# A change to a kernel

A Trainium2 kernel in raw Bass. Each change is traced through the code before it is run; then its result is given, and at the end why.

## The inputs

From the reference program:

~~~python
kernel_name = 'mk_adaln_d2_jaxref_r4_48ee40'
~~~

The reference program's inputs, by name, type and shape:

~~~text
L0_attn_x: float32 [4, 1024, 256]
L0_attn_w_qkv: float32 [768, 256]
L0_attn_w_conv1: float32 [256]
L0_ffn_Wr: float32 [48, 256]
L0_ffn_W1: float32 [48, 4, 256, 256]
L0_ffn_b1: float32 [48, 4, 256]
L0_ffn_W2: float32 [48, 4, 256, 64]
L0_ffn_b2: float32 [48, 4, 64]
L0_c: float32 [4, 256]
L0_wmod: float32 [256, 1536]
L1_attn_Wq: float32 [256, 16, 64]
L1_attn_Wk: float32 [256, 16, 64]
L1_attn_Wv: float32 [256, 16, 64]
L1_attn_Wo: float32 [16, 64, 256]
L1_attn_proj: float32 [64, 64]
L1_attn_W1: float32 [256, 1024]
L1_attn_b1: float32 [1024]
L1_attn_W2: float32 [1024, 256]
L1_attn_b2: float32 [256]
L1_attn_ln1_g: float32 [256]
L1_attn_ln1_b: float32 [256]
L1_attn_ln2_g: float32 [256]
L1_attn_ln2_b: float32 [256]
L1_ffn_W1: float32 [256, 1024]
L1_ffn_b1: float32 [1024]
L1_ffn_quantum_phases: float32 [1024]
L1_ffn_quantum_weights_real: float32 [1024]
L1_ffn_quantum_weights_imag: float32 [1024]
L1_ffn_W2: float32 [1024, 256]
L1_ffn_b2: float32 [256]
L1_c: float32 [4, 256]
L1_wmod: float32 [256, 1536]
~~~

## The kernel

This version passes the check below. Parts that the changes do not touch are left out, as marked.

~~~python
from contextlib import ExitStack
import concourse.bass as bass
from concourse import mybir
ALU = mybir.AluOpType
ACT = mybir.ActivationFunctionType
AX = mybir.AxisListType
F32 = mybir.dt.float32
F32R = mybir.dt.float32r
I32 = mybir.dt.int32
U32 = mybir.dt.uint32
P = 128
B, N, D = 4, 1024, 256
T = B * N
NT = T // P
TB = N // P
KD = D // P
G = 4
GT = G * P
NG = NT // G
E, S, M = 48, 4, 256
KS = D // S
CAP = int(1.5 * T / E)
# ... lines 23 to 26 left out
CF = DFF // P
# ... lines 28 to 37 left out
    def __init__(self, eng, sem, base=0):
        self.eng, self.sem, self.base, self.n = eng, sem, base, 0
# ... lines 40 to 54 left out
    def sb(self, name, shape, dt=F32):
        return self.ctx.enter_context(self.nc.sbuf_tensor(name, shape, dt))
    def ps(self, name, shape, dt=F32):
        return self.ctx.enter_context(self.nc.psum_tensor(name, shape, dt))
    def sem(self, name):
        handle = self.nc.alloc_semaphore(name=name)
        self.signals.append(handle)
        return handle
# ... lines 63 to 66 left out
def layer_norm_stats(v, mv_spare, st, mv, var, tiles, x_tile, eps, var_ready):
    for j in range(tiles):
        v.mark(v.eng.bn_stats(st[:, j, :], x_tile(j)))
    v.sync()
    v.eng.memset(mv_spare[:], 0.0)
    for j in range(tiles):
        v.mark(v.eng.bn_aggr(mv[:, j, :], st[:, j, :]))
    v.sync()
    v.eng.tensor_scalar(var[:, 0:tiles], mv[:, 0:tiles, 1], eps, None, ALU.add).then_inc(var_ready, 1)
def rsqrt_rows(pool, rstd, var, minus_half, tiles, rstd_ready):
    pool.tensor_tensor(rstd[:, 0:tiles], var[:, 0:tiles], minus_half[:, 0:tiles], ALU.pow).then_inc(rstd_ready, 1)
SHIFT_A, GAIN_A, SHIFT_B, GAIN_B = range(4)
FIRST_TILES, SECOND_TILES, FRONT_UPDATES = 2 * TB, 3 * TB // 2, 2 * G
def front(nc, mk, g, a):
    with ExitStack() as ctx:
# ... lines 82 to 92 left out
        st, mv, var, rstd = t.sb("st0", [P, TB, 6]), t.sb("mv0", [P, NT, 2]), t.sb("var0", [P, NT]), t.sb("rstd0", [P, NT])
# ... lines 94 to 102 left out
        gain, shift = g.modT[:, GAIN_A], g.modT[:, SHIFT_A]
# ... lines 104 to 121 left out
        x_turned, xT_ready, dots_done, var_ready, rstd_ready = (mk.sem("x_turned"), mk.sem("f_xT_ready"), mk.sem("dots_done"), mk.sem("f_var"),
# ... lines 123 to 136 left out
        own = mk.sem("front_dve")
        with nc.Block() as block:
# ... lines 139 to 163 left out
            def _(act):
# ... lines 165 to 169 left out
                act.activation(c_exp[:].rearrange("p l k b -> p (l k b)"), C_T, ACT.Exp, scale=-1.0).then_inc(c_exped, 1)
                act.wait_ge(w_turned, 1)
                for i in range(2):
                    act.activation(wT[:, i], wide[:, 2 * i:2 * i + 2, :], ACT.Copy).then_inc(w_copied, 1)
                for u in range(KD * FIRST_TILES // G):
                    n, k = u // KD, u % KD
                    act.wait_ge(x_turned, u + 1)
                    act.activation(xT[:, k, n * GT:(n + 1) * GT], ring[:, u % 2, :], ACT.Copy).then_inc(xT_ready, 1)
                def rows_of(l):
                    act.wait_ge(rows_done, l + 1)
                    act.activation(rows[:, l].rearrange("b s d -> b (s d)"), ring[0:B].rearrange("b i n -> b (i n)"), ACT.Copy).then_inc(rows_copied, 1)
                rows_of(0)
                act.wait_ge(mix_done, 1)
                act.activation(mix[:], mix_ps[0:B, 0:D], ACT.Copy).then_inc(mix_copied, 1)
# ... lines 184 to 186 left out
                act.activation(keys[:], wide[0:B, 0, :], ACT.Exp, bias=small[:, 1:2], accum_out=small[:, 2:3]).then_inc(keys_exp, 1)
# ... lines 188 to 191 left out
                act.activation(mix[:], mix_ps[0:B, 0:D], ACT.Copy).then_inc(mix_copied, 1)
                act.wait_ge(small_in, 32)
            @block.gpsimd
            def _(pool):
# ... lines 196 to 208 left out
                for b in range(B):
                    tiles = slice(b * TB, (b + 1) * TB)
                    pool.wait_ge(var_ready, b + 1)
                    rsqrt_rows(pool, rstd[:, tiles], var[:, tiles], g.minus_half, TB, rstd_ready)
# ... lines 213 to 229 left out
            def _(dve):
                v = Steps(dve, own)
                def statistics(b):
                    tiles = slice(b * TB, (b + 1) * TB)
                    dve.wait_ge(x_in[b], 16)
                    layer_norm_stats(v, g.spare, st, mv[:, tiles], var[:, tiles], TB, lambda j: g.x[:, b * TB + j, :], LN_EPS, var_ready)
# ... lines 236 to 258 left out
                def token_dots(products, done, tiles):
                    v(dve.tensor_tensor(by_batch(moved[:]), by_batch(mv[:, :, 0]), per_tile(sums[:, 0:B]), ALU.mult))
                    dve.wait_ge(done, 1)
                    v(dve.tensor_copy(dot[:, 0:tiles], products))
                    v(dve.tensor_tensor(moved[:], dot[:], moved[:], ALU.subtract))
                    v(dve.tensor_tensor(moved[:], moved[:], rstd[:], ALU.mult))
# ... lines 265 to 275 left out
                v.mark(dve.tensor_tensor(probe[:, :, B:2 * B], shift, every, ALU.mult))
# ... lines 277 to 279 left out
                for b in range(B):
                    statistics(b)
# ... lines 282 to 286 left out
                dve.wait_ge(rstd_ready, B)
                token_dots(DOT, dots_done, FIRST_TILES)
                v(dve.tensor_tensor(by_batch(pair[:, 1, :]), by_batch(moved[:]), per_tile(sums[:, B:2 * B]), ALU.add))
                v(dve.tensor_tensor(coef[:], pair[:, 1, :], rstd[:], ALU.mult))
                mask()
                dve.sem_inc(coef_ready, 1)
                v(dve.tensor_tensor(pair[:, 0, :], coef[:], mv[:, :, 0], ALU.mult))
                dve.sem_inc(pair_ready, 1)
                row_sums()
                v(dve.tensor_tensor(g.tok[:], pair[:, 1, :], pair[:, 1, :], ALU.subtract))
# ... lines 297 to 299 left out
                v(dve.scalar_tensor_tensor(offset[:], shift, float(D) ** -0.5, per_half(totals[:, B:2 * B]), ALU.mult, ALU.mult))
                dve.wait_ge(mix_turned, 1)
                v(dve.tensor_tensor(mixT[:], halves(MIX), per_half(totals[:, 0:B]), ALU.subtract))
# ... lines 303 to 318 left out
                v.mark(dve.tensor_tensor(probe[:, :, B:2 * B], shift, halves(VALUE), ALU.mult))
# ... lines 320 to 338 left out
                v(dve.tensor_tensor(coef[:], pair[:, 1, :], rstd[:], ALU.mult))
                mask()
                dve.sem_inc(coef2_ready, 1)
                v(dve.tensor_tensor(pair[:, 0, :], coef[:], mv[:, :, 0], ALU.mult))
# ... lines 343 to 350 left out
                v.mark(dve.tensor_tensor(offset[:], shift, per_half(totals[:, B:2 * B]), ALU.mult))
                dve.wait_ge(mix_turned, 2)
                v(dve.tensor_tensor(mixT[:], halves(MIX2), per_half(totals[:, 0:B]), ALU.subtract))
# ... lines 354 to 366 left out
                for j in range(FRONT_UPDATES):
# ... lines 368 to 473 left out
                pe.wait_ge(attn_ready, 1)
                for k in range(KD):
                    last = pe.transpose(ATTN[:, k * B:(k + 1) * B], keys[:, k * P:(k + 1) * P], g.ident[0:B, 0:B])
                last.then_inc(attn_turned, 1)
                mod_rows(1, 2)
                pe.wait_ge(attnT_ready, 1)
                for i in range(KD):
                    for k in range(KD):
                        last = pe.matmul(VALUE[:, i * B:(i + 1) * B], wqkv[:, 4 + k, i * P:(i + 1) * P], attnT[:, k, :],
                                         start=(k == 0), stop=(k == KD - 1))
                last.then_inc(value_probe_done, 1)
                pe.wait_ge(value_probed, 1)
                sum_of(SUM2, [probe[:, k, :] for k in range(KD)]).then_inc(sum2_done, 1)
                wide_probe(2, SECOND_TILES // TB)
                dots(DOT2, range(SECOND_TILES)).then_inc(dots2_done, 1)
                pe.wait_ge(peak_ready, 1)
                pe.transpose(PEAK_T, peak[:], g.ident[:]).then_inc(peak_turned, 1)
                pe.wait_ge(diag_ready, 1)
                pe.matmul(PEAKS, g.ones[0:B, :], peak_diag[:], start=True, stop=True).then_inc(peaks_done, 1)
                pe.wait_ge(rows_copied, 2)
                modulation((SB,), ring[:, 0, 0:KD * B])
                pe.wait_ge(coef2_ready, 1)
                pe.wait_ge(pair2_ready, 1)
                sum_of(ALL2, [pair[:].rearrange("p i n -> p (i n)")]).then_inc(all2_done, 1)
                mix_rows(2, mix2_done)
                turn_mix(2, MIX2)
                modulation((CB,), ring[:, 0, KD * B:2 * KD * B]).then_inc(modT_b_done, 1)
                pe.wait_ge(spread_ready, 1)
                for b in range(B):
                    for k in range(KD):
                        last = pe.matmul(wide[:, b, :], spread[:, k, b, :], wT[:, 1, k, :], start=(k == 0), stop=(k == KD - 1))
                    if b == 1:
                        last.then_inc(first_done, 1)
                last.then_inc(value_done, 1)
        mk.clear_signals()
RING = 8
BACK_AFTER = 1
TOP = 8
PHASES = 3
EP = E // PHASES
LISTS = P // EP
AHEAD, STARTS, ROUND_SLOTS, COUNTS_AT = 8, (0, 0, 12), (0, 4, 8), (0, 8, 24)
HALF = P // 2
FOLD_SLOT, ELU_SLOT, WAVE_SLOT = 3, 5, 7
def expert_choice(nc, mk, g, a):
    with ExitStack() as ctx:
        t = Maker(nc, ctx)
        w1 = t.sb("w1", [P, RING, S, KD, M])
        w2 = t.sb("w2", [P, RING, S, KD, KS])
        b2_rows, b2T = t.sb("b2_rows", [E, D]), t.sb("b2T", [P, KD, E])
        b1T = t.sb("b1T", [P, E * S, KD])
        index = t.sb("index", [P, E], U32)
        weight = t.sb("weight", [P, E])
        lists = t.sb("lists", [P, PHASES, GT])
        h_dram = nc.dram_tensor("h_dram", (T, D), F32, kind="Internal").ap()
        sums = g.expert_sums
        w_in = [mk.sem(f"w_in{q}") for q in range(RING)]
        mod = g.modb[:].rearrange("p b (s d) -> p b s d", s=6)
        def load_expert(eng, e, q):
            eng.dma_start(w1[:, q], a["L0_ffn_W1"][bass.ds(e, 1)].rearrange("a s (p k) m -> p (a s) k m", k=KD)).then_inc(w_in[q], 16)
            eng.dma_start(w2[:, q], a["L0_ffn_W2"][bass.ds(e, 1)].rearrange("a s (p k) n -> p (a s) k n", k=KD)).then_inc(w_in[q], 16)
        lists_in = [mk.sem("lists_in0"), mk.sem("lists_in1")]
        proj2 = t.sb("proj2", [MF, 2, DH])
        flat = lambda q: w1[:, q].rearrange("p s k m -> p (s k m)")
        w_raw = [flat(FOLD_SLOT + i).rearrange("p (k n) -> p k n", k=KD) for i in range(2)]
        w_elu = [flat(ELU_SLOT).rearrange("p (k n) -> p k n", k=KD), flat(ELU_SLOT + 1).rearrange("p (c n) -> p c n", c=CF)]
        w_wave = flat(WAVE_SLOT).rearrange("p (k n) -> p k n", k=KD)
        proj_in, fold_in, elu_w_in, wave_w_in = mk.sem("proj_in"), [mk.sem("fold_in0"), mk.sem("fold_in1")], mk.sem("elu_w_in"), mk.sem("wave_w_in")
        with ExitStack() as c3:
            t = Maker(nc, c3)
            stage = t.sb("logits_rows", [E, 2, GT])
# ... lines 545 to 554 stand in the diff
                                                             mk.sem("ec_wrT_copied"))
            h_out = [mk.sem("ec_h_out0"), mk.sem("ec_h_out1")]
            with nc.Block() as block:
# ... lines 558 to 564 stand in the diff
                        sp.dma_start(proj2[:, k, :], a["L1_attn_proj"]).then_inc(proj_in, 16)
                    for n in range(NG):
                        sp.wait_ge(h_ready, n + 1)
                        sp.dma_start(h_dram[n * GT:(n + 1) * GT, :].rearrange("(t p) d -> p t d", p=P), hg[:, n % 2]).then_inc(h_out[n % 2], 16)
                        if n >= 2:
                            spread(n - 2)
                    spread(NG - 2)
                    spread(NG - 1)
                    for k in range(2):
# ... lines 574 to 584 stand in the diff
                    def update(n):
                        for j in range(n * G, (n + 1) * G):
                            row = g.x[:, j, :]
                            v.mark(dve.scalar_tensor_tensor(row, g.gated[:, n // 2, :], g.tok[:, j:j + 1], row, ALU.mult, ALU.add))
                        v.sync()
                    def statistics(n):
# ... lines 591 to 625 stand in the diff
                            act.wait_ge(logits_done, n - 1)
                        for k in range(KD):
                            last = act.activation(hT[:, n % 2, k, :], tp[:, n % 2, k, :], ACT.Identity,
                                                  scale=g.modT[:, GAIN_B, k, n // 2:n // 2 + 1], bias=g.modT[:, SHIFT_B, k, n // 2:n // 2 + 1])
                        last.then_inc(hT_ready, 1)
                    def load_ahead(n):
                        if n < 2:
                            act.dma_start(w_raw[n], a[("L1_attn_Wk", "L1_attn_Wq")[n]].rearrange("(k p) h d -> p k (h d)", p=P)).then_inc(fold_in[n], 16)
                        if n == 2:
                            act.dma_start(w_elu[0], a["L1_attn_W1"].rearrange("(k p) n -> p k n", p=P)).then_inc(elu_w_in, 16)
                        if n == 3:
                            act.dma_start(w_elu[1], a["L1_attn_W2"].rearrange("(c p) n -> p c n", p=P)).then_inc(elu_w_in, 16)
                        if n == 4:
                            act.dma_start(w_wave, a["L1_ffn_W1"].rearrange("(k p) n -> p k n", p=P)).then_inc(wave_w_in, 16)
                    def rows(n):
                        act.wait_ge(back_done, n + 1)
                        if n >= 2:
                            act.wait_ge(h_out[n % 2], 16 * (n // 2))
                        act.activation(hg[:, n % 2], back[:], ACT.Copy).then_inc(h_ready, 1)
                    act.wait_ge(wrT_done, 1)
                    act.activation(wrT[:], lp[:, 0, 0:KD * E].rearrange("p (k e) -> p k e", k=KD), ACT.Copy).then_inc(wrT_copied, 1)
                    act.activation(b1T[:].rearrange("p (i r) k -> p k i r", i=2),
# ... lines 648 to 658 stand in the diff
                    for k in range(KD):
                        pe.transpose(lp[:, 0, k * E:(k + 1) * E], g.wr[:, k * P:(k + 1) * P], g.ident[0:E, 0:E])
                        for i in range(2):
                            last = pe.transpose(tp[:, 1, 0, (2 * k + i) * 2 * E:(2 * k + i + 1) * 2 * E],
                                                g.b1_rows[:, i, k::KD], g.ident[0:2 * E, 0:2 * E])
                    last.then_inc(wrT_done, 1)
                    pe.wait_ge(wrT_copied, 2)
                    def half_logits(n, c):
                        last = pe.matmul(lp[0:E, n % 2, :], wrT[:, c, :], hT[:, n % 2, c, :], start=(c == 0), stop=(c == KD - 1))
                        if c == KD - 1:
                            last.then_inc(logits_done, 1)
                    for n in range(NG):
                        pe.wait_ge(z_ready, n + 1)
                        if n >= 2:
                            pe.wait_ge(hT_ready, n - 1)
                        for c in range(KD):
                            for j in range(G):
                                last = pe.transpose(tp[:, n % 2, c, j * P:(j + 1) * P], z[:, n % 2, j, c * P:(c + 1) * P], g.ident[:])
                        last.then_inc(turned, 1)
                        if n:
                            half_logits(n - 1, 1)
                        pe.wait_ge(hT_ready, n + 1)
                        if n:
                            pe.wait_ge(h_ready, n)
                        for j in range(G):
                            for c in range(KD):
                                last = pe.transpose(back[:, j, c * P:(c + 1) * P], hT[:, n % 2, c, j * P:(j + 1) * P], g.ident[:])
                        last.then_inc(back_done, 1)
                        if n >= 2:
                            pe.wait_ge(logits_out, n - 1)
                        half_logits(n, 0)
                    half_logits(NG - 1, 1)
        with ExitStack() as c2:
            t = Maker(nc, c2)
            XG, LEAD = 8, 5
            slot = t.sb("slot", [P, XG, 1], U32)
            xg = t.sb("xg", [P, XG, D])
            xT = t.sb("xT", [P, 2, KD, P])
            act_h = t.sb("act_h", [P, 2, S * KD, P])
            y, yT = t.sb("y", [P, 2, D]), t.sb("yT", [P, 2, KD, P])
            x_ps = t.ps("x_ps", [P, 2, D])
            h_ps = t.ps("h_ps", [P, 2, S * KD, P])
            yT_ps, y_ps = t.ps("yT_ps", [P, KD, P]), t.ps("y_ps", [P, D])
            pick_ps = t.ps("pick_ps", [P, 2, 2 * P])
            fold_ps = h_ps[:].rearrange("p q c n -> p (q c n)")
            top, at, at_f = t.sb("top", [P, CAP]), t.sb("at", [P, CAP], U32), t.sb("at_f", [P, CAP])
            picks, topT, order, kept = t.sb("picks", [P, 2, HALF]), t.sb("topT", [P, HALF]), t.sb("order", [HALF, 2, P]), t.sb("kept", [HALF, P])
            edge_row, edge, stat, pos = t.sb("edge_row", [EP, 2]), t.sb("edge", [P, 2]), t.sb("stat", [P, 3]), t.sb("pos", [P, 7])
            off, shifts, bits_u, bits = t.sb("off", [P, 1], U32), t.sb("shifts", [P, 7], U32), t.sb("bits_u", [P, 7], U32), t.sb("bits", [P, 2, 7])
            rows_i, sign_i, sign = t.sb("rows_i", [P, 1], I32), t.sb("sign_i", [P, 1], I32), t.sb("list_sign", [P, 1])
            ranks_i, ranks, keep, ex = t.sb("ranks_i", [P, P], I32), t.sb("ranks", [P, P]), t.sb("keep", [P, P]), t.sb("top_ex", [P, P])
            moved = t.sb("moved_list", [P, 2, P])
            moved_w = t.sb("moved_weights", [P, 2, P])
            same, before, by_expert = t.sb("same", [P, P]), t.sb("before", [P, P]), t.sb("by_expert", [P, EP])
            total, by_total, inv = t.sb("list_total", [P, 1]), t.sb("by_total", [P, EP]), t.sb("inv_total", [P, EP])
            w_turned = t.sb("w_turned", [P, CH, D])
            features = t.sb("features", [P, P])
            w2_part = t.sb("w2_part", [P, D])
            of_pair = lambda ap, i: ap.rearrange("p (q i e) -> p i q e", i=2, e=EP)[:, i]
            GB_, DB_, N_, REM, OFF, ROOM, TAKEN = range(7)
            xg_in = [mk.sem(f"xg_in{q}") for q in range(XG)]
            slot_set, turned, xT_ready, up_done, gelu_done, down_done, y_ready = (
                mk.sem("slot_set"), mk.sem("xg_turned"), mk.sem("xT_ready"), mk.sem("up_done"),
                mk.sem("gelu_done"), mk.sem("down_done"), mk.sem("y_ready"))
            added = [mk.sem("added_even"), mk.sem("added_odd")]
            carried, y_free, y_biased, y_back = mk.sem("pool_carried"), mk.sem("y_free"), mk.sem("y_biased"), mk.sem("y_back")
            b2_in = mk.sem("b2_in")
            mod_in, cols_in, w2_summed = mk.sem("mod1_in"), mk.sem("cols_in"), mk.sem("w2_summed")
            fold_turned, fold_copied, fold_done, fold_ready, blank = (
                mk.sem("fold_turned"), mk.sem("fold_copied"), mk.sem("fold_done"), mk.sem("fold_ready"), mk.sem("features_blank"))
            fold_out = [mk.sem("fold_out0"), mk.sem("fold_out1")]
            elu_consts, wave_consts, consts_out = mk.sem("elu_consts"), mk.sem("wave_consts_done"), mk.sem("consts_out")
            own, same_ready, tables = mk.sem("top_dve"), mk.sem("same_ready"), mk.sem("pick_tables")
# ... lines 732 to 737 left out
            with nc.Block() as block:
                @block.sync
                def _(sp):
# ... lines 741 to 761 left out
                    for e in range(E - RING):
# ... lines 763 to 766 left out
                def _(pool):
# ... lines 768 to 771 left out
                    def gather(e):
                        if e % EP == 0:
                            pool.wait_ge(indexed, e // EP + 1)
                        if e >= XG:
                            pool.wait_ge(turned, e - XG + 1)
# ... lines 777 to 781 left out
                    steps = iter(range(1, 3 * E))
# ... lines 783 to 809 left out
                    for e in range(E):
                        scatter(e)
                        if e + LEAD < E:
# ... lines 813 to 816 left out
                    for done in added:
                        pool.wait_ge(done, 16 * (E // 2))
                @block.scalar
                def _(act):
                    def x_copy(e):
                        act.wait_ge(turned, e + 1)
                        act.activation(xT[:, e % 2], x_ps[:, e % 2, :].rearrange("p (k n) -> p k n", k=KD), ACT.Copy).then_inc(xT_ready, 1)
                    def gelu(e):
                        act.wait_ge(up_done, e + 1)
                        for s in range(S):
                            for c in range(KD):
                                last = act.activation(act_h[:, e % 2, s * KD + c, :], h_ps[:, e % 2, s * KD + c, :], ACT.Gelu,
                                                      bias=b1T[:, e * S + s, c:c + 1])
                        last.then_inc(gelu_done, 1)
                    def weigh(e):
                        act.wait_ge(y_back, e + 1)
                        act.wait_ge(y_free, e + 1)
                        act.activation(y[:, e % 2, :], y_ps[:], ACT.Copy, scale=weight[:, e:e + 1]).then_inc(y_ready, 1)
                    def exps(p):
                        act.wait_ge(edge_ready, p + 1)
                        act.activation(ex[:], top[:], ACT.Exp, bias=edge[:, 1:2]).then_inc(top_exp, 1)
                    act.wait_ge(fold_turned, 1)
                    act.wait_ge(blank, 1)
                    for i in range(2):
                        rows = slice(i * DH, (i + 1) * DH)
                        last = act.activation(features[rows, i * MF:(i + 1) * MF], fold_ps[rows, 0:MF], ACT.Copy, scale=DN)
                    last.then_inc(fold_copied, 1)
                    for i in range(2):
                        act.wait_ge(fold_turned, i + 2)
                        act.activation(w_turned[:].rearrange("p c d -> p (c d)"), fold_ps, ACT.Copy).then_inc(fold_copied, 1)
                        act.wait_ge(fold_done, i + 1)
                        act.activation(w_raw[i].rearrange("p k n -> p (k n)"), fold_ps, ACT.Copy).then_inc(fold_ready, 1)
# ... lines 849 to 851 left out
                    act.activation(g.elu_const[:], fold_ps[:, 0:CF], ACT.Copy)
                    act.activation(g.w2_sum[:], fold_ps[:, 512:512 + D], ACT.Copy)
                    act.wait_ge(wave_consts, 1)
                    act.activation(b2T[:], fold_ps[:, 1536:1536 + KD * E].rearrange("p (k e) -> p k e", k=KD), ACT.Copy)
                    act.activation(g.wave_const[:].rearrange("p c b -> p (c b)"), fold_ps[:, 1024:1024 + CF * B], ACT.Copy).then_inc(consts_out, 1)
# ... lines 857 to 862 left out
                    for e in range(E):
                        if e + 1 < E:
                            gelu(e + 1)
                        weigh(e)
                        if e + 3 < E:
# ... lines 868 to 873 left out
                def _(dve):
                    v = Steps(dve, own)
# ... lines 876 to 985 left out
                    for done in lists_in:
                        dve.wait_ge(done, 16 * PHASES * (NG // 2))
# ... lines 988 to 1003 left out
                    for e in range(E):
                        add(e)
                        for p in range(1, PHASES):
# ... lines 1007 to 1037 left out
                def _(pe):
# ... lines 1039 to 1068 left out
                    def turn(e):
# ... lines 1070 to 1072 left out
                        last.then_inc(turned, 1)
# ... lines 1074 to 1135 left out
                    for k in range(KD):
                        last = pe.transpose(fold_ps[:, 1536 + k * E:1536 + (k + 1) * E], b2_rows[:, k * P:(k + 1) * P], g.ident[0:E, 0:E])
# ... lines 1138 to 1150 left out
                    for e in range(E):
                        if e + 1 < E:
                            up(e + 1)
                        if e + 2 < E:
                            turn(e + 2)
                        for p in range(1, PHASES):
# ... lines 1157 to 1173 left out
                    for e in (E - 2, E - 1):
                        back(e)
        mk.clear_signals()
KV_RING = 3
# ... lines 1178 to 1206 left out
def performer_keys(nc, mk, g, a, f):
    use, order = key_ring_order()
    with ExitStack() as ctx:
# ... lines 1210 to 1217 left out
        st, mv, var, rstd = t.sb("k_st", [P, G, 6]), t.sb("k_mv", [P, G, 2]), t.sb("k_var", [P, G]), t.sb("k_rstd", [P, G])
# ... lines 1219 to 1225 left out
        var_ready, rstd_ready, h_ready, h_out = mk.sem("k_var_ready"), mk.sem("k_rstd_ready"), mk.sem("k_h_ready"), [mk.sem(f"k_h_out{i}") for i in range(KV_RING)]
        turned, turn_high, turn_low = mk.sem("k_turned"), mk.sem("k_turn_high"), mk.sem("k_turn_low")
# ... lines 1228 to 1233 left out
        own, next_in, rows_in = mk.sem("k_dve"), mk.sem("qw_in"), mk.sem("q_rows_in")
        freed = {"turn": turn_low, "key": squared, "dash": shifted, "total": total_used}
        with nc.Block() as block:
# ... lines 1237 to 1267 left out
            def _(pool):
                def power(n):
                    pool.wait_ge(var_ready, n + 1)
                    rsqrt_rows(pool, rstd, var, g.minus_half, G, rstd_ready)
# ... lines 1272 to 1293 left out
            def _(dve):
                v = Steps(dve, own)
# ... lines 1296 to 1305 left out
                def statistics(n):
                    tile = lambda j: g.x[:, n * G + j, :]
                    layer_norm_stats(v, g.spare, st, mv, var, G, tile, LN_EPS, var_ready)
                def rows(n):
                    dve.wait_ge(rstd_ready, n + 1)
                    h = hk[:, n % KV_RING]
                    for j in range(G):
                        v.mark(dve.tensor_scalar(h[:, j, :], g.x[:, n * G + j, :], mv[:, j, 0:1], rstd[:, j:j + 1], ALU.subtract, ALU.mult))
# ... lines 1314 to 1317 left out
                def turned_low(n):
                    dve.wait_ge(turn_high, n + 1)
                    part = [x[:, n % 2] for x in hT]
                    dve.tensor_tensor(part[1], slot(use["turn", n]).rearrange("p (k n) -> p k n", k=KD), part[0].bitcast(F32),
                                      ALU.subtract).then_inc(turn_low, 1)
                def weights_low(i, source):
                    dve.wait_ge(w_high, i + 1)
                    dve.tensor_tensor(w[i % 2][1][:], source[i % 2], w[i % 2][0][:].bitcast(F32), ALU.subtract).then_inc(w_low, 1)
# ... lines 1326 to 1328 left out
                def shift(i):
# ... lines 1330 to 1334 left out
                    dve.tensor_tensor(dash[:, n % 2, j, :].rearrange("p (h m) -> p h m", h=H), ps.rearrange("p (h m) -> p h m", h=H),
                                      half_diag[:, j, :].unsqueeze(2).to_broadcast([P, H, MF]), ALU.subtract).then_inc(shifted, 1)
# ... lines 1337 to 1341 left out
                def refer(n):
# ... lines 1343 to 1350 left out
                    else:
                        v(dve.tensor_copy(neg_peak[:], so_far))
                        v(dve.tensor_tensor(so_far, so_far, g.pool_max[:], ALU.max))
                        v(dve.tensor_tensor(ratio[:], neg_peak[:], so_far, ALU.subtract))
# ... lines 1355 to 1377 left out
                statistics(0)
# ... lines 1379 to 1384 left out
                statistics(1)
                rows(1)
                for n in range(-1, NG):
# ... lines 1388 to 1396 left out
                    for j in range(G):
                        i = (n + 1) * G + j
                        diag(i)
                        shift(i)
                        if n >= 0 and n + 2 < NG:
                            if j == 0:
                                both_sums(n + 2)
                            if j == 1:
                                join(n + 2)
                                statistics(n + 2)
# ... lines 1407 to 1413 left out
            def _(act):
                def turned_high(n):
                    act.wait_ge(turned, n + 1)
                    for k in range(KD):
                        out, rows = hT[0][:, n % 2, k, :], slot(use["turn", n])[:, k * GT:(k + 1) * GT]
                        if n < NG:
                            last = act.activation(out, rows, ACT.Copy, accum_out=f.h_sum[:, n, k:k + 1])
                        else:
                            last = act.activation(out, rows, ACT.Copy)
                    last.then_inc(turn_high, 1)
                def square(i):
# ... lines 1425 to 1427 left out
                    act.activation(squares[:, i % 2, :], slot(use["key", i]), ACT.Square, scale=0.5 ** 0.5 * DN).then_inc(squared, 1)
                def exps(n, first, last):
# ... lines 1430 to 1433 left out
                    for j in range(first, last):
                        e = dash[:, n % 2, j, :]
                        act.activation(e, e, ACT.Exp, bias=neg_peak[:]).then_inc(exp_done, 1)
                act.wait_ge(w_in, 32)
                for i in range(2):
                    act.activation(w[i][0][:], raw[i], ACT.Copy).then_inc(w_high, 1)
# ... lines 1440 to 1451 left out
                for i in range(2):
                    act.wait_ge(w_low, 2)
                    act.activation(w[i][0][:], next_raw[i], ACT.Copy).then_inc(w_high, 1)
            @block.tensor
            def _(pe):
# ... lines 1457 to 1460 left out
                def turn(n):
# ... lines 1462 to 1471 left out
                    last.then_inc(turned, 1)
# ... lines 1473 to 1535 left out
def performer_queries(nc, mk, g, a, f):
    use, order = query_ring_order()
    with ExitStack() as ctx:
# ... lines 1539 to 1554 left out
        turned, turn_high, turn_low = mk.sem("q_turned"), mk.sem("q_turn_high"), mk.sem("q_turn_low")
# ... lines 1556 to 1562 left out
        own, gate_in = mk.sem("q_dve"), mk.sem("gate_in")
# ... lines 1564 to 1571 left out
        with nc.Block() as block:
# ... lines 1573 to 1597 left out
            def _(pool):
# ... lines 1599 to 1604 left out
                for i in range(2):
                    pool.wait_ge(rows_var, i + 1)
                    rsqrt_rows(pool, nf.rstd, nf.var, g.minus_half, G, rows_rstd)
            @block.vector
            def _(dve):
                v = Steps(dve, own)
                def turned_low(n):
                    part = [x[:, n % 2] for x in hT]
                    dve.wait_ge(turn_high, n)
                    dve.tensor_tensor(part[1], slot(use["turn", n]).rearrange("p (k n) -> p k n", k=KD), part[0].bitcast(F32),
                                      ALU.subtract).then_inc(turn_low, 1)
# ... lines 1616 to 1623 left out
                def shift(i):
# ... lines 1625 to 1630 left out
                    dve.tensor_tensor(by_head(e[:, i % 3, :]), ps, move[:].unsqueeze(2).to_broadcast([P, H, MF]),
                                      ALU.subtract).then_inc(shifted, 1)
                def normalise(i):
                    row = e[:, i % 3, :]
                    dve.wait_ge(exp_done, i + 1)
                    v.sync()
                    v(dve.scalar_tensor_tensor(prod.rearrange("p (i d) -> p i d", i=B), row.rearrange("p (i d) -> p i d", i=B), KERN_EPS,
                                               f.ksum(i // TB), ALU.add, ALU.mult))
                    v(dve.tensor_reduce(total[:], by_head(prod), AX.X, ALU.add))
                    v(dve.reciprocal(inv[:], total[:]))
                    dve.scalar_tensor_tensor(by_head(row), by_head(row), KERN_EPS, inv[:].unsqueeze(2).to_broadcast([P, H, MF]),
                                             ALU.add, ALU.mult).then_inc(normed, 1)
# ... lines 1643 to 1648 left out
                def net_stats(i):
# ... lines 1650 to 1652 left out
                    layer_norm_stats(v, g.spare, nf.st, nf.mv, nf.var, G, lambda j: nf.rows[:, i, j, :], ENC_EPS, rows_var)
                def net_shift(i):
                    dve.wait_ge(rows_rstd, i + 1)
                    dve.scalar_tensor_tensor(nf.shift, nf.mv[:, :, 0], -1.0, nf.rstd, ALU.mult, ALU.mult).then_inc(rows_shift, 1)
                def net_weights_low(k):
                    dve.wait_ge(net_high, k + 1)
                    dve.tensor_tensor(nf.w1[1][:, k], nf.raw[:, k], nf.w1[0][:, k].bitcast(F32), ALU.subtract).then_inc(net_low, 1)
                def net_turned_low():
                    for k in range(KD):
                        dve.wait_ge(rows_high, k + 1)
                        dve.scalar_tensor_tensor(nf.rowsT[1][:, k], slot(use["rows", 0])[:, k * GT:(k + 1) * GT], g.ln1_col[:, 0, k:k + 1],
                                                 nf.rowsT[0][:, k].bitcast(F32), ALU.mult, ALU.subtract).then_inc(rows_low, 1)
                v.mark(dve.memset(kv, 0.0))
                v(dve.reduce_max(common[:], f.peak[:], AX.X))
                v(dve.tensor_scalar(alpha[:], f.peak[:], common[:], None, ALU.subtract))
# ... lines 1668 to 1673 left out
                for s in range(-Q_AHEAD, NT + 2):
                    i = s + Q_AHEAD
                    if 0 <= s + 1 < NT:
                        normalise(s + 1)
# ... lines 1678 to 1681 left out
                    if i < NT:
                        shift(i)
# ... lines 1684 to 1699 left out
            def _(act):
                def turned_high(n):
                    act.wait_ge(turned, n)
                    act.activation(hT[0][:, n % 2], slot(use["turn", n]).rearrange("p (k n) -> p k n", k=KD), ACT.Copy).then_inc(turn_high, 1)
                def square(i):
# ... lines 1705 to 1707 left out
                    act.activation(squares, slot(use["query", i]), ACT.Square, scale=0.5 ** 0.5 * DN).then_inc(squared, 1)
# ... lines 1709 to 1711 left out
                def cross(i):
# ... lines 1713 to 1715 left out
                    act.activation(qnT[:, i % 2], turn_ps[:], ACT.Copy).then_inc(crossed_out, 1)
                def spread(b):
                    shaped = slot(use["kv", b]).rearrange("p (c n) -> p c n", c=CH)
                    act.wait_ge(kv_done, b + 1)
                    act.activation(kv[0:DH, :, 0:MF], shaped[0:DH, :, 0:MF], ACT.Copy)
                    act.activation(kv[DH:P, :, MF:P], shaped[DH:P, :, MF:P], ACT.Copy).then_inc(kv_ready, 1)
                def combined(b):
                    for half in range(2):
                        act.wait_ge(kv_out_done, 2 * b + half + 1)
                        act.activation(kv_out(b)[:, half * CH // 2:(half + 1) * CH // 2, :],
                                       slot(use["out", 2 * b + half]).rearrange("p (c d) -> p c d", c=CH // 2), ACT.Copy).then_inc(kv_out_ready, 1)
                def net_weights_high(k):
                    if k == 0:
                        act.wait_ge(raw_in, 16)
                    act.activation(nf.w1[0][:, k], nf.raw[:, k], ACT.Copy).then_inc(net_high, 1)
                def net_normalise(i):
                    act.wait_ge(rows_shift, i + 1)
                    for j in range(G):
                        row = nf.rows[:, i, j, :]
                        last = act.activation(row, row, ACT.Identity, scale=nf.rstd[:, j:j + 1], bias=nf.shift[:, j:j + 1])
                    last.then_inc(rows_normed, 1)
                def net_turned_high():
                    act.wait_ge(rows_turned, 1)
                    for k in range(KD):
                        act.activation(nf.rowsT[0][:, k], slot(use["rows", 0])[:, k * GT:(k + 1) * GT], ACT.Copy,
                                       scale=g.ln1_col[:, 0, k:k + 1]).then_inc(rows_high, 1)
# ... lines 1742 to 1768 left out
            def _(pe):
# ... lines 1770 to 1773 left out
                def turn(n):
# ... lines 1775 to 1781 left out
                    last.then_inc(turned, 1)
# ... lines 1783 to 1852 left out
class Early:
    def __init__(self, rows, rowsT, raw, w1, small):
        self.rows, self.rowsT, self.raw, self.w1 = rows, rowsT, raw, w1
        self.st = small[:, 0:6 * G].rearrange("p (j n) -> p j n", j=G)
        self.mv = small[:, 6 * G:8 * G].rearrange("p (j n) -> p j n", j=G)
        self.var, self.rstd, self.shift = (small[:, (8 + i) * G:(9 + i) * G] for i in range(3))
# ... lines 1859 to 1899 left out
def networks(nc, mk, keep, g, a, f, out):
# ... lines 1901 to 1908 left out
    with ExitStack() as ctx:
# ... lines 1910 to 1924 left out
        st, mv, var, rstd, shift = (t.sb("ff_st", [P, G, 6]), t.sb("ff_mv", [P, G, 2]), t.sb("ff_var", [P, G]), t.sb("ff_rstd", [P, G]),
# ... lines 1926 to 1946 left out
        var_ready, rstd_ready, shift_ready, rows_ready = (mk.sem("ff_var_ready"), mk.sem("ff_rstd_ready"), mk.sem("ff_shift_ready"),
# ... lines 1948 to 1954 left out
        own = mk.sem("ff_net_dve")
        W = CF * NG
        with nc.Block() as block:
# ... lines 1958 to 1982 left out
            def _(act):
                def weights_high(i):
                    act.wait_ge(raw_in, 16 * i)
                    act.activation(w1[i][0][:], raw[:], ACT.Copy).then_inc(high_done, 1)
                def weights2_high(i):
                    act.wait_ge(raw2_in, 16 * (i + 1))
                    act.activation(w2[i][0][:], raw2[:], ACT.Copy).then_inc(high2_done, 1)
                def high_part(m):
# ... lines 1991 to 1993 left out
                    act.activation(hid_hi[:, m % PARTS, :], hid[:, m % WHOLES, :], ACT.Copy).then_inc(part_high, 1)
                def normalise(n):
                    act.wait_ge(shift_ready, n - 1)
                    if n > 2:
                        act.wait_ge(full, turn_use(n - 2, KD - 1) + 1)
                    for j in range(G):
                        source = rows[:, n % 2, j, :] if is_elu(n) else g.x[:, (n - NG) * G + j, :]
                        last = act.activation(rows[:, n % 2, j, :], source, ACT.Identity, scale=rstd[:, j:j + 1], bias=shift[:, j:j + 1])
                    last.then_inc(rows_ready, 1)
                def turned_high(n):
                    for i in range(KD):
                        scale = ln1_col[:, 0, i:i + 1] if is_elu(n) else gain_col[:, i, batch(n):batch(n) + 1]
                        act.wait_ge(full, turn_use(n, i) + 1)
                        act.activation(rowsT[0][n % 2][:, i, :], slot(turn_use(n, i)), ACT.Copy, scale=scale).then_inc(turn_high, 1)
                def elu_chunk(m):
                    u, bias = chunk_use(m), b1_elu[:, m % CF:m % CF + 1]
# ... lines 2010 to 2012 left out
                    act.activation(first[:, m % 2, :], slot(u), ACT.Relu, bias=bias)
                    act.activation(slot(u), slot(u), ACT.Exp, bias=bias).then_inc(exp_done, 1)
                def whole_turns(m):
# ... lines 2016 to 2018 left out
                    act.activation(whole[:, m % 2, :], slot(chunk_use(m)), ACT.Identity, scale=STEP,
                                   bias=offset[:, m % CF, batch(m // CF):batch(m // CF) + 1]).then_inc(turns_done, 1)
                def sin(m):
# ... lines 2022 to 2024 left out
                    act.activation(sine[:, m % 2, :], first[:, m % 2, :], ACT.Sin, scale=FULL,
                                   bias=angle[:, m % CF, batch(m // CF):batch(m // CF) + 1]).then_inc(sine_done, 1)
                act.wait_ge(b1_ready, 1)
                for n in range(ITEMS):
                    if n == NG:
                        act.wait_ge(angles, 1)
                        act.activation(wav[:, SINE, :], part[:, 0, :], ACT.Sin, scale=FULL)
                        act.activation(wav[:, COSINE, :], part[:, 1, :], ACT.Sin, scale=FULL).then_inc(sines, 1)
                        act.wait_ge(wave_consts, 1)
                    for c in range(CF):
# ... lines 2035 to 2055 left out
                        if c == 3 and n == 1 or c == ROWS_AT + 1 and 2 <= n and n + 1 < ITEMS:
                            normalise(n + 1)
# ... lines 2058 to 2061 left out
            def _(pool):
                def row_power(n):
                    pool.wait_ge(var_ready, n - 1)
                    rsqrt_rows(pool, rstd, var, g.minus_half, G, rstd_ready)
# ... lines 2066 to 2068 left out
                def low_part(m):
# ... lines 2070 to 2072 left out
                    pool.tensor_tensor(hid_lo[:, m % PARTS, :], hid[:, m % WHOLES, :], hid_hi[:, m % PARTS, :].bitcast(F32),
                                       ALU.subtract).then_inc(part_low, 1)
# ... lines 2075 to 2103 left out
            def _(dve):
                v = Steps(dve, own)
                def row_stats(n):
# ... lines 2107 to 2113 left out
                    layer_norm_stats(v, g.spare, st, mv, var, G, source, ENC_EPS if is_elu(n) else LN_EPS, var_ready)
                def row_shift(n):
                    dve.wait_ge(rstd_ready, n - 1)
                    dve.scalar_tensor_tensor(shift[:], mv[:, :, 0], -1.0, rstd[:], ALU.mult, ALU.mult).then_inc(shift_ready, 1)
                def turned_low(n):
                    for i in range(KD):
                        scale = ln1_col[:, 0, i:i + 1] if is_elu(n) else gain_col[:, i, batch(n):batch(n) + 1]
                        dve.wait_ge(turn_high, (n - 1) * KD + i + 1)
                        dve.scalar_tensor_tensor(rowsT[1][n % 2][:, i, :], slot(turn_use(n, i)), scale,
                                                 rowsT[0][n % 2][:, i, :].bitcast(F32), ALU.mult, ALU.subtract).then_inc(ring_free, 1)
                def weights_low(i):
                    dve.wait_ge(high_done, i)
                    dve.tensor_tensor(w1[i][1][:], raw[:], w1[i][0][:].bitcast(F32), ALU.subtract).then_inc(low_done, 1)
                def weights2_low(i):
                    dve.wait_ge(high2_done, i + 1)
                    dve.tensor_tensor(w2[i][1][:], raw2[:], w2[i][0][:].bitcast(F32), ALU.subtract).then_inc(low2_done, 1)
# ... lines 2130 to 2137 left out
                def rest_of_turn(m):
# ... lines 2139 to 2141 left out
                    dve.scalar_tensor_tensor(first[:, m % 2, :], slot(chunk_use(m)), STEP, whole[:, m % 2, :], ALU.mult,
                                             ALU.subtract).then_inc(rest_done, 1)
# ... lines 2144 to 2175 left out
                def scale_rows(n):
                    for j in range(G):
                        v.mark(dve.scalar_tensor_tensor(back[:, j, :], back[:, j, :], mv2[:, j, 0:1], gain[:, batch(n), :],
                                                        ALU.subtract, ALU.mult))
# ... lines 2180 to 2206 left out
                def wave_start():
                    v(dve.tensor_scalar(part[:, 0, :], wav[:, THETA, :], TURN, None, ALU.mult))
                    v(dve.tensor_scalar(part[:, 0, :], part[:, 0, :], ROUND, ROUND, ALU.add, ALU.subtract))
# ... lines 2210 to 2212 left out
                    for i, ahead in ((0, 0.0), (1, 0.25)):
                        v(dve.tensor_scalar(part[:, i, :], wav[:, THETA, :], ahead, ROUND, ALU.add, ALU.add))
                        v(dve.tensor_scalar(part[:, i, :], part[:, i, :], ROUND, ahead, ALU.subtract, ALU.subtract))
                        v(dve.tensor_tensor(part[:, i, :], wav[:, THETA, :], part[:, i, :], ALU.subtract))
# ... lines 2217 to 2229 left out
                def row_vectors():
                    dve.wait_ge(vec_in, 64)
                    v(dve.tensor_tensor(vec[:, LN1_B, :], vec[:, LN1_B, :], vec[:, B2, :], ALU.add))
                    v(dve.tensor_tensor(vec[:, LN1_B, :], vec[:, LN1_B, :], g.w2_sum[:], ALU.subtract))
# ... lines 2234 to 2341 left out
def program(nc, a, out):
    with ExitStack() as ctx:
        mk = Maker(nc, ctx)
# ... lines 2345 to 2358 left out
        with ExitStack() as c:
            w = Maker(nc, c)
            g.modT, g.gated, g.tok = w.sb("modT", [P, 4, KD, B]), w.sb("gated", [P, B, D]), w.sb("tok", [P, NT])
            g.wr, g.b1_rows = w.sb("wr", [E, D]), w.sb("b1_rows", [2 * E, 2, M])
# ... lines 2363 to 2386 left out
~~~

## The check

Each version is built for the chip and then run in the instruction-level simulator with its race detector on. The run must end, and the outputs must be finite and agree with the reference within bounds. A version can fail by a data race, a semaphore race, a deadlock, NaN or inf, wrong values, a read of memory that it has not written, or a refusal by the build. The simulator fills memory that was never written with NaN and refuses most reads of bytes that still belong to an earlier tile.

## Change 1, to the kernel above

~~~diff
--- before.py
+++ after.py
@@ -545,10 +545,9 @@
             z, hg = t.sb("z", [P, 2, G, D]), t.sb("hg", [P, 2, G, D])
             hT = t.sb("hT", [P, 2, KD, GT])
             wrT = t.sb("wrT", [P, KD, E])
-            st, mv, var, rstd, shift = (t.sb("st1", [P, G, 6]), t.sb("mv1", [P, 2, G, 2]), t.sb("var1", [P, 2, G]), t.sb("rstd1", [P, 2, G]),
-                                        t.sb("shift1", [P, 2, G]))
+            st, mv, var, rstd = t.sb("st1", [P, G, 6]), t.sb("mv1", [P, 2, G, 2]), t.sb("var1", [P, 2, G]), t.sb("rstd1", [P, 2, G])
             tp, lp, back = t.ps("tp1", [P, 2, KD, GT]), t.ps("lp1", [P, 2, GT]), t.ps("back1", [P, G, D])
-            own, var_ready, rstd_ready, shift_ready = mk.sem("ec_dve"), mk.sem("ec_var"), mk.sem("ec_rstd"), mk.sem("ec_shift")
+            own, var_ready, rstd_ready, last_logits = mk.sem("ec_dve"), mk.sem("ec_var"), mk.sem("ec_rstd"), mk.sem("ec_last_logits")
             z_ready, turned, hT_ready, back_done, h_ready = (mk.sem("ec_z"), mk.sem("ec_turned"), mk.sem("ec_hT"), mk.sem("ec_back"),
                                                              mk.sem("ec_h"))
             logits_done, logits_out, wrT_done, wrT_copied = (mk.sem("ec_logits"), mk.sem("ec_logits_out"), mk.sem("ec_wrT"),
@@ -558,7 +557,10 @@
                 @block.sync
                 def _(sp):
                     def spread(n):
-                        sp.wait_ge(logits_out, n + 1)
+                        if n < NG - 1:
+                            sp.wait_ge(logits_out, n + 1)
+                        else:
+                            sp.wait_ge(last_logits, 1)
                         for i in range(PHASES):
                             sp.dma_start(lists[n * EP:(n + 1) * EP, i, :], stage[i * EP:(i + 1) * EP, n % 2, :]).then_inc(lists_in[n % 2], 16)
                     for k in range(2):
@@ -574,11 +576,20 @@
                         sp.wait_ge(h_out[k], 16 * (NG // 2))
                 @block.gpsimd
                 def _(pool):
+                    def normalise(n):
+                        pool.wait_ge(rstd_ready, n + 1)
+                        if n >= 2:
+                            pool.wait_ge(turned, n - 1)
+                        for j in range(G):
+                            last = pool.tensor_scalar(z[:, n % 2, j, :], g.x[:, n * G + j, :], mv[:, n % 2, j, 0:1], rstd[:, n % 2, j:j + 1],
+                                                      ALU.subtract, ALU.mult)
+                        last.then_inc(z_ready, 1)
                     for n in range(NG):
                         pool.wait_ge(var_ready, n + 1)
                         if n >= 2:
-                            pool.wait_ge(shift_ready, n - 1)
+                            pool.wait_ge(z_ready, n - 1)
                         rsqrt_rows(pool, rstd[:, n % 2], var[:, n % 2], g.minus_half, G, rstd_ready)
+                        normalise(n)
                 @block.vector
                 def _(dve):
                     v = Steps(dve, own)
@@ -591,35 +602,22 @@
                         if n >= 2:
                             dve.wait_ge(z_ready, n - 1)
                         layer_norm_stats(v, g.spare, st, mv[:, n % 2], var[:, n % 2], G, lambda j: g.x[:, n * G + j, :], LN_EPS, var_ready)
-                    def shift_of(n):
-                        dve.wait_ge(rstd_ready, n + 1)
-                        dve.scalar_tensor_tensor(shift[:, n % 2], mv[:, n % 2, :, 0], -1.0, rstd[:, n % 2], ALU.mult, ALU.mult).then_inc(shift_ready, 1)
-                    def logits_copy(n):
-                        dve.wait_ge(logits_done, n + 1)
-                        if n >= 2:
-                            dve.wait_ge(lists_in[n % 2], 16 * PHASES * (n // 2))
-                        dve.tensor_copy(stage[:, n % 2, :], lp[0:E, n % 2, :]).then_inc(logits_out, 1)
                     statistics(0)
-                    for n in range(NG):
-                        if FRONT_UPDATES // G <= n + 1 < NG:
-                            update(n + 1)
-                        shift_of(n)
-                        if n + 1 < NG:
-                            statistics(n + 1)
-                        if n >= 2:
-                            logits_copy(n - 2)
-                    logits_copy(NG - 2)
-                    logits_copy(NG - 1)
+                    for n in range(1, NG):
+                        if n >= FRONT_UPDATES // G:
+                            update(n)
+                        statistics(n)
+                    last = NG - 1
+                    dve.wait_ge(logits_done, NG)
+                    dve.wait_ge(lists_in[last % 2], 16 * PHASES * (last // 2))
+                    dve.tensor_copy(stage[:, last % 2, :], lp[0:E, last % 2, :]).then_inc(last_logits, 1)
                 @block.scalar
                 def _(act):
-                    def normalise(n):
-                        act.wait_ge(shift_ready, n + 1)
+                    def logits_copy(n):
+                        act.wait_ge(logits_done, n + 1)
                         if n >= 2:
-                            act.wait_ge(turned, n - 1)
-                        for j in range(G):
-                            last = act.activation(z[:, n % 2, j, :], g.x[:, n * G + j, :], ACT.Identity, scale=rstd[:, n % 2, j:j + 1],
-                                                  bias=shift[:, n % 2, j:j + 1])
-                        last.then_inc(z_ready, 1)
+                            act.wait_ge(lists_in[n % 2], 16 * PHASES * (n // 2))
+                        act.activation(stage[:, n % 2, :], lp[0:E, n % 2, :], ACT.Copy).then_inc(logits_out, 1)
                     def modulate(n):
                         act.wait_ge(turned, n + 1)
                         if n >= 2:
@@ -648,11 +646,12 @@
                                    tp[:, 1, 0, 0:2 * 2 * 2 * E].rearrange("p (k i r) -> p k i r", k=KD, i=2),
                                    ACT.Copy).then_inc(wrT_copied, 1)
                     for n in range(NG):
-                        normalise(n)
                         load_ahead(n)
                         if n:
                             rows(n - 1)
                         modulate(n)
+                        if n:
+                            logits_copy(n - 1)
                     rows(NG - 1)
                 @block.tensor
                 def _(pe):
~~~

### Trace

1. Hunks in order.
 - Hunk 1 drops `shift` and `shift_ready` and adds the semaphore `last_logits`.
 - Hunk 2 makes SP's `spread(7)` wait on `last_logits` and `spread(0..6)` on `logits_out`.
 - Hunk 3 puts `normalise` on Pool (reads `g.x`, `mv`, `rstd`, writes `z`, increments `z_ready`). The guard on `rsqrt_rows` changes from `shift_ready` to `z_ready`.
 - Hunk 4 removes `shift_of` and the DVE `logits_copy`. DVE keeps update, statistics and one copy of group 7, and ACT gains `logits_copy` (reads `lp`, writes `stage`).
 - Hunk 5 removes `normalise(n)` from the ACT loop and appends `logits_copy(n - 1)`.

2. Constants: T = 4096, NT = 32, G = 4, NG = 8, GT = 512, PHASES = 3, EP = 16, FRONT_UPDATES // G = 2. PSUM is unchanged: `tp1` takes 8 KiB (4 banks), `lp1` 4 KiB (2 banks), `back1` 4 KiB (2 banks). SBUF loses `shift1`, so space does not grow.

3. Are the new Pool operands legal? `pool.tensor_scalar(z[:, n % 2, j, :], g.x[...], mv[:, n % 2, j, 0:1], rstd[:, n % 2, j:j + 1], ALU.subtract, ALU.mult)` has [P, 256] fp32 input and output and two [P, 1] fp32 scalars, all in SBUF. The Trainium skill's PSUM page bars GpSimd from PSUM; none of these is there. The arithmetic is (x - mean) * rstd, equal to the former x * rstd - mean * rstd up to rounding.

4. Who writes what Pool reads?
 - `mv`: `bn_aggr` is marked, `v.sync()` follows, and only then does the `var` instruction increment `var_ready`. Pool waits `var_ready >= n + 1` before `rsqrt_rows`, so `mv` of group n has landed.
 - `rstd`: Pool waits `rstd_ready >= n + 1` on its own increment, so the same-engine read-after-write is covered by a semaphore. That is what the skill's GPSIMD page asks for where cores might differ; here each core even reads its own partitions.
 - `g.x`: `update(n)` ends in `v.sync()` before `statistics(n)`, so `var_ready` covers rows 4n to 4n+3. Groups 0 and 1 were updated in `front`, eight tiles by `FRONT_UPDATES`.

5. Write-after-read on the Pool side.
 - `z` slot n % 2 was last read by the transposes of group n-2. `pool.wait_ge(turned, n - 1)` covers them: n=2 needs 1, n=7 needs 6.
 - `rstd` slot n % 2 was last read by `normalise(n - 2)`. The wait `z_ready >= n - 1` holds after it: n=2 needs 1.
 - The increment sits on the fourth of four Pool instructions. Each core takes them in FIFO order, and the skill says an instruction completes only when all eight cores are done, so the fourth implies the other three.

6. Write-after-read on the DVE side. `statistics(n)` waits `z_ready >= n - 1` and then rewrites `mv[n % 2]` and `var[n % 2]`. Pool's readers of that `var` slot (`rsqrt_rows(n-2)`) and that `mv` slot (`normalise(n-2)`) both precede that increment. `st` has one slot, but `bn_aggr(n-1)` is synced before `bn_stats(n)`. Does `update(n)`, which has no wait on Pool, overwrite rows Pool is reading? Pool can be at group n-1 or earlier, whose rows are different. For n=2, rows 8 to 11 are untouched by readers of groups 0 and 1.

7. Loop of DVE: the old code called update(2..7) and statistics(1..7) with statistics(0) in front. The new `range(1, NG)` gives statistics 1..7 and update for n >= 2, the same set.

8. ACT's `logits_copy`, counted by hand. Calls at n = 1..7 copy groups 0..6, so `logits_out` ends at 7. SP's `spread(6)` waits for 7, and `spread(7)` waits for `last_logits` 1. PE waits `logits_out >= n - 1`, at most 6. No wait exceeds its total. Each semaphore has a single incrementing engine: ACT for `logits_out`, DVE for `last_logits`, Pool for `z_ready`.

9. Does the ACT order make a cycle? Iteration 1: `rows(0)` needs `back_done` 1 from PE iteration 0; `modulate(1)` needs `turned` 2; `logits_copy(0)` needs `logits_done` 1, issued by PE in iteration 1 right after `turned`, before it waits `hT_ready` 2. That is free.
 Iteration 3: `rows(2)` increments `h_ready` to 3; `modulate(3)` needs `turned` 4 and `logits_done` 2; `logits_copy(2)` needs `logits_done` 3 and `lists_in[0] >= 48`. That count comes from `spread(0)`, which SP reaches at its n=2 after `h_ready >= 3`, already given by `rows(2)`, and `logits_out >= 1`, given in ACT iteration 1. PE iteration 3 first needs the end of iteration 2, whose `logits_out >= 1` was also given by then.
 Iteration 7: `logits_copy(6)` needs `logits_done` 7 and `lists_in[0] >= 144`, thus `spread(4)` at SP n=6 after `h_ready` 7 from `rows(6)`, just earlier. PE's iteration 7 needs `z_ready` 8 and `hT_ready` 6; for its iteration 6, `logits_out >= 5` came from `logits_copy(4)` in ACT iteration 5. Every edge points backward.

10. Tail. PE before `half_logits(7, 0)` waits `logits_out >= 6`, given in ACT iteration 6 by `logits_copy(5)`. `half_logits(7, 1)` brings `logits_done` to 8. DVE waits 8 and `lists_in[1] >= 16 * 3 * 3 = 144`, spreads 1, 3, 5. `spread(5)` is at SP n=7 behind `h_ready` 8, from `rows(7)`, which waits `back_done` 8 and `h_out[1] >= 48`. None waits on DVE's copy. The end total is 192 per `lists_in`, matching the later `16 * PHASES * (NG // 2)`.

11. Can DMA counts be met early? On `lists_in[q]` a spread adds three times 16, and the next spread of that parity starts only after the copy that waited for the former's full total. For parity 1 at the end, ACT is replaced by DVE, and `spread(7)` follows `last_logits`, itself after 144. The skill's warning about two DMAs filling one count is met, as each wait asks for all that are in flight.

12. Bytes of `stage`: DVE writes slot 1 for group 7. The prior writer is ACT with group 5, and the reader is `spread(5)`. Both are ordered by `lists_in[1] >= 144`, the writer through `logits_out` 6 to SP.

13. PSUM banks. ACT reads `lp` bank (n-1) % 2 after `logits_done >= n`; the next PE write there, `half_logits(n + 1, 0)`, waits `logits_out >= n`. PE meanwhile writes the other bank. DVE's read of bank 1 comes after the last PE matmul, and ACT by then reads at most `lp` bank 0 or `back`. The initial use of `lp` bank 0 for `wrT` is fenced by `wrT_copied` 2.

14. Moved `load_ahead(0)`: it no longer follows a statistics wait. Its target is `w1` ring slots 3 and 4, which the printed lines of this block do not otherwise touch; ACT is already inside the new block. The tail of `front` and the Block's closing barrier are not printed, but no wait guarding those bytes was removed.

15. Leftover names: `shift_of`, `shift` and `shift_ready` of this block have no remaining use in the printed lines. `turned` in Pool is `ec_turned` at the time the block is traced; `last` is local in each engine function.

16. Weighing: no fault stands. The riskiest new access is Pool's reading of `mv` and `rstd` against DVE's and Pool's rewriting two groups later; `dve.wait_ge(z_ready, n - 1)` and `pool.wait_ge(z_ready, n - 1)` close it. The split last copy is closed by its own `last_logits`. The remaining doubt is rounding at the expert choice. The forecast is that the version passes.

Verdict before the run: it passes the check (chance of passing: 90 in 100).

### Result

The version passed the check.

## Why change 1 passed

A near version deadlocked:

~~~text
DeadlockException: Deadlock detected!
simulate(): machine quiescent with 6 timeline(s) still parked — deadlock:
  Core 0: ACT waits for SP, SP waits for ACT.
  Core 0: ACT is stuck at I-1166 (Activation, kernel.py:613): lists_in1 (Sem109) is 96 and must be >= 144. SP I-869 (DMACopy, kernel.py:562) would add 16, but comes 1 instruction after I-867, where SP is stuck; 5 more instructions would add to it.
  Core 0: SP is stuck at I-867 (DMACopy, kernel.py:567): ec_h (Sem122) is 7 and must be >= 8. ACT I-1169 (Activation, kernel.py:635) would add 1, but comes 2 instructions after I-1166, where ACT is stuck.
[cut]
~~~

From that version to this one:

~~~diff
--- before.py
+++ after.py
@@ -548,5 +548,5 @@
             st, mv, var, rstd = t.sb("st1", [P, G, 6]), t.sb("mv1", [P, 2, G, 2]), t.sb("var1", [P, 2, G]), t.sb("rstd1", [P, 2, G])
             tp, lp, back = t.ps("tp1", [P, 2, KD, GT]), t.ps("lp1", [P, 2, GT]), t.ps("back1", [P, G, D])
-            own, var_ready, rstd_ready = mk.sem("ec_dve"), mk.sem("ec_var"), mk.sem("ec_rstd")
+            own, var_ready, rstd_ready, last_logits = mk.sem("ec_dve"), mk.sem("ec_var"), mk.sem("ec_rstd"), mk.sem("ec_last_logits")
             z_ready, turned, hT_ready, back_done, h_ready = (mk.sem("ec_z"), mk.sem("ec_turned"), mk.sem("ec_hT"), mk.sem("ec_back"),
                                                              mk.sem("ec_h"))
@@ -558,5 +558,8 @@
                 def _(sp):
                     def spread(n):
-                        sp.wait_ge(logits_out, n + 1)
+                        if n < NG - 1:
+                            sp.wait_ge(logits_out, n + 1)
+                        else:
+                            sp.wait_ge(last_logits, 1)
                         for i in range(PHASES):
                             sp.dma_start(lists[n * EP:(n + 1) * EP, i, :], stage[i * EP:(i + 1) * EP, n % 2, :]).then_inc(lists_in[n % 2], 16)
@@ -605,4 +608,8 @@
                             update(n)
                         statistics(n)
+                    last = NG - 1
+                    dve.wait_ge(logits_done, NG)
+                    dve.wait_ge(lists_in[last % 2], 16 * PHASES * (last // 2))
+                    dve.tensor_copy(stage[:, last % 2, :], lp[0:E, last % 2, :]).then_inc(last_logits, 1)
                 @block.scalar
                 def _(act):
@@ -646,5 +653,4 @@
                         if n:
                             logits_copy(n - 1)
-                    logits_copy(NG - 1)
                     rows(NG - 1)
                 @block.tensor
~~~

The easiest place to break is the last trip. The slot for group 7 can be overwritten only after `spread(5)`, since the copy waits for `lists_in[1]` at 16 * 3 * 3 = 144. SP issues `spread(5)` at n = 7, behind `sp.wait_ge(h_ready, n + 1)`, which needs 8, and the eighth increment is ACT's `rows(NG - 1)`.

The near version put `logits_copy(NG - 1)` before `rows(NG - 1)` on ACT. Its message shows the cycle: ACT at I-1166 with `lists_in1` at 96 (`spread(1)` and `spread(3)`), and SP at I-867 with `ec_h` at 7, while I-1169, which would raise it, stands behind I-1166 on ACT.

Here DVE makes that copy after its own loop, so ACT goes straight to `rows(NG - 1)`. Then `h_ready` reaches 8, `spread(5)` runs, and DVE's wait is met.

The separate `last_logits` is not what removes the cycle. DVE's copy is already ordered after ACT's `logits_copy(6)`: its wait for 144 needs `spread(5)`, which needs `rows(7)`, queued on ACT behind that copy. The separate semaphore keeps each count with one incrementing engine; a shared `logits_out` was not run. The other copies are safe because `logits_copy(n - 1)` follows `rows(n - 1)` in the same trip. The rule comes from the code's queue order and waits, confirmed by the message.

On a chip. No chip run of this version is shown, and a pass in the simulator leaves that open.

The trace in hindsight. Step 10 decided it: `spread(5)` stands behind `h_ready` 8 from `rows(7)`, and nothing in that chain waits on DVE's copy. Step 9 gave the same for the earlier trips, and its counts hold: 48 and 144.

Step 14 is false where it gives the target of `load_ahead(0)` as "w1 ring slots 3 and 4": `w_raw[0]` is `flat(FOLD_SLOT)`, slot 3; slot 4 belongs to `load_ahead(1)`. That step also called the tail of `front` not printed, yet the end of its tensor stream and `mk.clear_signals()` are printed; the body of `clear_signals` and other lines of `front` are left out.

Step 8's counts, and its one incrementing engine per semaphore, hold. The result settles the rounding doubt of step 16 for these inputs.

To carry over. When a copy that waits for a DMA moves to another engine's queue, check for the last trip whether that DMA's issuer waits on something queued later on the same engine, and give an increment from a second engine its own semaphore if the two are not ordered.
